# A change to a kernel

A Trainium2 kernel in Tile for eight cores. Each change is traced through the code before it is run; then its result is given, and at the end why.

## The inputs

From the reference program:

~~~python
kernel_name = 'mk_adj_resnorm_d4_adj_r2_b4bfcc'
~~~

The reference program's inputs, by name, type and shape, before any split over the cores:

~~~text
x: bfloat16 [128, 128, 128]
adj: bfloat16 [128, 128]
L0_gnn_Wg0: bfloat16 [128, 128]
L0_gnn_bg0: bfloat16 [128]
L0_gnn_Wg1: bfloat16 [128, 128]
L0_gnn_bg1: bfloat16 [128]
L0_gnn_Wih: bfloat16 [4, 512, 128]
L0_gnn_Whh: bfloat16 [4, 512, 128]
L0_gnn_bih: bfloat16 [4, 512]
L0_gnn_bhh: bfloat16 [4, 512]
L1_gnn_W: bfloat16 [128, 384]
L2_gnn_W1: bfloat16 [256, 128]
L2_gnn_b1: bfloat16 [256]
L2_gnn_g1: bfloat16 [256]
L2_gnn_be1: bfloat16 [256]
L2_gnn_W2: bfloat16 [128, 256]
L2_gnn_b2: bfloat16 [128]
L2_gnn_g2: bfloat16 [128]
L2_gnn_be2: bfloat16 [128]
L3_gnn_W: bfloat16 [3, 128, 128]
L3_gnn_bias: bfloat16 [128]
~~~

## The kernel

This version passes the check below. Lines that stand in the diff are not repeated here, as marked.

~~~python
from concourse import mybir, bass
from concourse.kernels.custom_comms.mesh import tile_mesh_allgather_device
bf = mybir.dt.bfloat16
f32 = mybir.dt.float32
A = mybir.ActivationFunctionType
O = mybir.AluOpType
X = mybir.AxisListType.X
GROUPS = [list(range(8))]
EPS = 1e-5
NEG = -1e30
def input_shard_spec():
    return {"x": (("core_a", "core_b", "hbm"), None, None)}
def kernel(tc, ins, outs):
    nc = tc.nc
    ins = {k: v[tuple(slice(None) for _ in v.shape)] for k, v in ins.items()}
    V, S, G, T = nc.vector, nc.scalar, nc.gpsimd, nc.tensor
    with (
# ... lines 18 to 56 stand in the diff
        nc.sync.dma_start(out=w1[:], in_=ins["L2_gnn_W1"].rearrange("(a c) d -> c a d", c=128))
        w2 = cp.tile([128, 256], bf, name="w2")
        nc.sync.dma_start(out=w2[:], in_=ins["L2_gnn_W2"])
        w3 = cp.tile([128, 3, 128], bf, name="w3")
        nc.sync.dma_start(out=w3[:], in_=ins["L3_gnn_W"].rearrange("k f o -> f k o"))
        bnp = cp.tile([6, 128], bf, name="bnp")
        nc.sync.dma_start(out=bnp[0:2, :], in_=ins["L2_gnn_g1"].rearrange("(a c) -> a c", c=128))
        nc.sync.dma_start(out=bnp[2:4, :], in_=ins["L2_gnn_be1"].rearrange("(a c) -> a c", c=128))
        nc.sync.dma_start(out=bnp[4:5, :], in_=ins["L2_gnn_g2"].unsqueeze(0))
        nc.sync.dma_start(out=bnp[5:6, :], in_=ins["L2_gnn_be2"].unsqueeze(0))
        b3 = cp.tile([1, 128], bf, name="b3")
# ... lines 68 to 114 stand in the diff
                V.tensor_scalar(dst, p3[:], 0.0, None, O.max)
# ... lines 116 to 205 stand in the diff
            for b in range(4):
                V.bn_stats(st[:, b, :], src4[:, b, :])
# ... lines 208 to 274 stand in the diff
                        o0 = (bb * 4 + h) * 33
                        T.matmul(po[:, o0 : o0 + 33], pT[h][:, b * 128 : (b + 1) * 128], va[:, b, h, :], start=(bb == 0 and h == 0), stop=(bb == 1 and h == 3))
                pov = po[:, 0:264].rearrange("p (a c) -> p a c", c=33)
                rc = wp.tile([128, 8], f32, name="rc")
# ... lines 279 to 285 stand in the diff
                    O.add,
# ... lines 287 to 333 stand in the diff
        V.memset(ones1[:], 1.0)
        an = cp.tile([128, 128], f32, name="an")
        anT = cp.tile([128, 128], f32, name="anT")
        V.tensor_tensor(an[:], adj[:], ident[:], O.add)
        V.tensor_tensor(anT[:], adjT[:], ident[:], O.add)
        ad = cp.tile([128, 128], f32, name="ad")
        V.tensor_tensor(ad[:], adj[:], ident[:], O.mult)
        dg = cp.tile([128, 4], f32, name="dg")
        V.reduce_sum(dg[:, 0:1], an[:], axis=X)
        V.reduce_sum(dg[:, 1:2], anT[:], axis=X)
        V.reduce_sum(dg[:, 2:3], ad[:], axis=X)
        deg = cp.tile([128, 1], f32, name="deg")
        V.tensor_tensor(deg[:], dg[:, 0:1], dg[:, 1:2], O.add)
        deg2 = cp.tile([128, 1], f32, name="deg2")
        V.tensor_tensor(deg2[:], deg[:], dg[:, 2:3], O.subtract)
        V.tensor_scalar(deg2[:], deg2[:], -1.0, None, O.add)
        dinv = cp.tile([128, 1], f32, name="dinv")
# ... lines 351 to 363 stand in the diff
        T.transpose(pw[:, 384:512], w2[:, 128:256], ident[:])
# ... lines 365 to 371 stand in the diff
        V.tensor_tensor(a3[:, 0, :], adjT[:], ident[:], O.mult)
        G.affine_select(out=a3[:, 1, :], in_=adjT[:], compare_op=O.is_gt, fill=0.0, base=0, pattern=[[-1, 128]], channel_multiplier=1)
# ... lines 374 to 391 stand in the diff
                V.bn_aggr(mv[:, k, :], stats[:, k, :, :].rearrange("p a b -> p (a b)"))
            snd = cp.tile([128, nh, 2], f32, name="snd" + tag)
            V.tensor_copy(snd[:, :, 0], mv[:, :, 0])
            V.tensor_tensor(snd[:, :, 1], mv[:, :, 0], mv[:, :, 0], O.mult)
            V.tensor_tensor(snd[:, :, 1], snd[:, :, 1], mv[:, :, 1], O.add)
            rcv = cp.tile([128, 8, nh * 2], f32, name="rcv" + tag)
            tile_mesh_allgather_device(
                tc, rcv[:], snd[:].rearrange("p a b -> p (a b)"), "R p f -> S p R f", replica_groups=GROUPS
            )
            sm = cp.tile([128, nh, 2], f32, name="sm" + tag)
            V.tensor_reduce(sm[:].rearrange("p a b -> p (a b)"), rcv[:].rearrange("p r f -> p f r"), X, O.add)
            V.tensor_scalar(sm[:], sm[:], 0.125, None, O.mult)
            ve = cp.tile([128, nh], f32, name="bve" + tag)
            V.tensor_tensor(ve[:], sm[:, :, 0], sm[:, :, 0], O.mult)
            V.tensor_tensor(ve[:], sm[:, :, 1], ve[:], O.subtract)
            V.tensor_scalar(ve[:], ve[:], 0.0, EPS, O.max, O.add)
            rs = cp.tile([128, nh], f32, name="brs" + tag)
            G.tensor_tensor(rs[:], ve[:], nhalf[:, 0:nh], O.pow)
            return mv, sm, rs
        mv1, sm1, rs1 = combine(st1, 2, "1")
        sc1 = cp.tile([128, 2], f32, name="sc1")
        V.tensor_tensor(sc1[:], rs1[:], bnc[:, 0:2], O.mult)
        bi1 = cp.tile([128, 2], f32, name="bi1")
        V.tensor_tensor(bi1[:], sm1[:, :, 0], sc1[:], O.mult)
        V.tensor_tensor(bi1[:], bnc[:, 2:4], bi1[:], O.subtract)
        nb1 = cp.tile([128, 2], f32, name="nb1")
        V.tensor_scalar(nb1[:], bi1[:], -1.0, None, O.mult)
        st2 = cp.tile([128, 1, 4, 6], f32, name="st2")
        oT = cp.tile([128, 16, 128], bf, name="oT")
        pos = []
        for q in range(4):
            hb = []
            for hf in range(2):
                pz = misc()
                T.matmul(pz[:], w1T[:, hf * 128 : (hf + 1) * 128], aT[:, 4 * q : 4 * q + 4, :].rearrange("p a b -> p (a b)"), start=True, stop=True)
                hq = wp.tile([128, 512], bf, name="hq", tag=f"hq{hf}")
                if hf == 0:
                    S.activation(hq[:], pz[:], A.Relu, bias=bi1[:, 0:1], scale=sc1[:, 0:1])
                else:
                    V.tensor_scalar(hq[:], pz[:], sc1[:, 1:2], nb1[:, 1:2], O.mult, O.max)
                hb.append(hq)
            po = misc()
            pos.append(po[:])
            for hf in range(2):
                T.matmul(pos[q], w2T[:, hf, :], hb[hf][:], start=(hf == 0), stop=(hf == 1))
            V.bn_stats(st2[:, 0, q, :], pos[q])
        mv2, sm2, rs2 = combine(st2, 1, "2")
        nlm = cp.tile([128, 1], f32, name="nlm")
        V.tensor_scalar(nlm[:], mv2[:, 0, 0:1], -1.0, None, O.mult)
        for q in range(4):
            S.activation(oT[:, 4 * q : 4 * q + 4, :].rearrange("p a b -> p (a b)"), pos[q], A.Identity, bias=nlm[:])
        sc2 = cp.tile([128, 1], f32, name="sc2")
        V.tensor_tensor(sc2[:], rs2[:], bnc[:, 4:5], O.mult)
        bi2 = cp.tile([128, 1], f32, name="bi2")
        V.tensor_tensor(bi2[:], sm2[:, :, 0], mv2[:, 0, 0:1], O.subtract)
        V.tensor_tensor(bi2[:], bi2[:], sc2[:], O.mult)
        V.tensor_tensor(bi2[:], bnc[:, 5:6], bi2[:], O.subtract)
        d2 = cp.tile([128, 128], bf, name="d2")
        V.tensor_scalar(d2[:], cen[:], sc2[:], None, O.mult)
        b2 = cp.tile([128, 128], bf, name="b2")
        V.tensor_copy(b2[:], bi2[:].to_broadcast([128, 128]))
        outb = cp.tile([128, 16, 128], bf, name="outb")
        every = cp.tile([128, 4, 8, 512], bf, name="every")
        for q in range(4):
            qs = slice(4 * q, 4 * q + 4)
            py = misc()
            T.matmul(py[:], ident[:], x2[:, qs, :].rearrange("p a b -> p (a b)"), start=True, stop=False)
            T.matmul(py[:], b2[:], cen4[:].rearrange("p a b -> p (a b)"), start=False, stop=False)
            for b in range(4):
                T.matmul(py[:, b * 128 : (b + 1) * 128], oT[:, 4 * q + b, :], d2[:], start=False, stop=(b == 3))
            py4 = py[:].rearrange("p (a b) -> p a b", b=128)
            mv, rstd = ln_stats(py4, "3")
            x3 = wp.tile([128, 4, 128], bf, name="x3")
            V.tensor_tensor(x3[:], py4, rstd[:].unsqueeze(2).to_broadcast([128, 4, 128]), O.mult)
            yk = wp.tile([128, 4, 3, 128], bf, name="yk")
            for bp in range(2):
                for bb in range(2):
                    pk = misc()
                    T.matmul(pk[:, 0:384], x3[:, bp * 2 + bb, :], a3[:].rearrange("p a b -> p (a b)"), start=True, stop=True)
                    eng = S.copy if bb == 0 else V.tensor_copy
                    eng(yk[:, 2 * bp + bb, :, :].rearrange("p k i -> p (k i)"), pk[:, 0:384])
            po = misc()
            T.matmul(po[:], ident[:], x3[:].rearrange("p a b -> p (a b)"), start=True, stop=False)
            T.matmul(po[:], ones1[:], b34[:].rearrange("p a b -> p (a b)"), start=False, stop=False)
            for b in range(4):
                for k in range(3):
                    T.matmul(po[:, b * 128 : (b + 1) * 128], yk[:, b, k, :], w3[:, k, :], start=False, stop=(b == 3 and k == 2))
            po4 = po[:].rearrange("p (a b) -> p a b", b=128)
            mv, rstd = ln_stats(po4, "4")
            nms = wp.tile([128, 4], f32, name="nms")
            V.tensor_tensor(nms[:], mv[:, :, 0], rstd[:], O.mult)
            V.tensor_scalar(nms[:], nms[:], -1.0, None, O.mult)
            for b in range(4):
                if b % 2 == 0:
                    S.activation(outb[:, 4 * q + b, :], po4[:, b, :], A.Identity, bias=nms[:, b : b + 1], scale=rstd[:, b : b + 1])
                else:
                    V.tensor_scalar(outb[:, 4 * q + b, :], po4[:, b, :], mv[:, b, 0:1], rstd[:, b : b + 1], O.subtract, O.mult)
            tile_mesh_allgather_device(
                tc, every[:, q, :, :], outb[:, qs, :].rearrange("p a b -> p (a b)"), "R p f -> S p R f", replica_groups=GROUPS
            )
            for r in range(8):
                (nc.sync, nc.scalar)[r % 2].dma_start(
                    out=outs[0][r * 16 + 4 * q : r * 16 + 4 * q + 4, :, :].rearrange("b t d -> t b d"),
                    in_=every[:, q, r, :].rearrange("p (a b) -> p a b", b=128),
                )
~~~

## The check

Each version is built for the chip and then run in the instruction-level simulator with its race detector on. The run must end, and the outputs must be finite and agree with the reference within bounds. A version can fail by a data race, a semaphore race, a deadlock, NaN or inf, wrong values, a read of memory that it has not written, or a refusal by the build. The simulator fills memory that was never written with NaN and refuses most reads of bytes that still belong to an earlier tile. Tile gives a tile its slot at its first write; tiles of one tag take their slots in the order in which the code first writes them, while other ready work may be reordered; a deadlock over slots is found when the kernel is built.

## Change 1, to the kernel above

~~~diff
--- before.py
+++ after.py
@@ -18,39 +18,48 @@
         tc.sbuf_pool(name="const", bufs=1) as cp,
         tc.sbuf_pool(name="work", bufs=2) as wp,
         tc.sbuf_pool(name="lp", bufs=1) as lp,
-        tc.sbuf_pool(name="w4", bufs=4) as w4,
-        tc.psum_pool(name="pm", bufs=8) as pm,
+        tc.psum_pool(name="pg", bufs=4) as pgp,
+        tc.psum_pool(name="pl", bufs=1) as plp,
     ):
+        def pgt(dt=f32, n=512):
+            return pgp.tile([128, n], dt, name="pg", tag="pg")
+        def plt(k, dt=f32, n=512):
+            return plp.tile([128, n], dt, name=f"pl{k}", tag=f"pl{k}")
+        turn = [0]
+        def pla(dt=f32, n=512):
+            turn[0] += 1
+            return plt(turn[0] % 4, dt, n)
         def misc(dt=f32, n=512):
-            return pm.tile([128, n], dt, name="misc", tag="misc")
+            turn[0] += 1
+            return pgt(dt, n) if turn[0] % 2 else plt(turn[0] // 2 % 4, dt, n)
         adj = cp.tile([128, 128], bf, name="adj")
         nc.sync.dma_start(out=adj[:], in_=ins["adj"])
         x = cp.tile([128, 16, 128], bf, name="x")
-        def load_x(q):
-            nc.sync.dma_start(
+        def load_x(eng, q):
+            eng.dma_start(
                 out=x[:, 4 * q : 4 * q + 4, :], in_=ins["x"][4 * q : 4 * q + 4].rearrange("b t d -> t b d")
             )
-        load_x(0)
+        load_x(nc.sync, 0)
         wg = cp.tile([128, 2, 128], bf, name="wg")
         bg = cp.tile([1, 2, 128], bf, name="bg")
         nc.scalar.dma_start(out=wg[:, 0, :], in_=ins["L0_gnn_Wg0"])
         nc.scalar.dma_start(out=bg[:, 0, :], in_=ins["L0_gnn_bg0"].unsqueeze(0))
-        nc.scalar.dma_start(out=bg[:, 1, :], in_=ins["L0_gnn_bg1"].unsqueeze(0))
-        nc.scalar.dma_start(out=wg[:, 1, :], in_=ins["L0_gnn_Wg1"])
         wih_d = ins["L0_gnn_Wih"].rearrange("p r h -> (p r) h")
         whh_d = ins["L0_gnn_Whh"].rearrange("p r h -> (p r) h")
+        nc.scalar.dma_start(out=wg[:, 1, :], in_=ins["L0_gnn_Wg1"])
+        nc.scalar.dma_start(out=bg[:, 1, :], in_=ins["L0_gnn_bg1"].unsqueeze(0))
         wi1 = cp.tile([128, 4, 128], bf, name="wi1")
-        nc.scalar.dma_start(out=wi1[:], in_=wih_d[0:512, :].rearrange("(g u) h -> u g h", u=128))
-        bl = cp.tile([16, 2, 128], bf, name="bl")
-        nc.scalar.dma_start(out=bl[:, 0, :], in_=ins["L0_gnn_bih"].rearrange("p (g u) -> (p g) u", u=128))
-        nc.scalar.dma_start(out=bl[:, 1, :], in_=ins["L0_gnn_bhh"].rearrange("p (g u) -> (p g) u", u=128))
-        load_x(1)
+        nc.sync.dma_start(out=wi1[:], in_=wih_d[0:512, :].rearrange("(u k) h -> u k h", k=4))
+        bl = cp.tile([8, 4, 128], bf, name="bl")
+        nc.scalar.dma_start(out=bl[0:4, :, :], in_=ins["L0_gnn_bih"].rearrange("p (g u) -> g p u", u=128))
+        nc.scalar.dma_start(out=bl[4:8, :, :], in_=ins["L0_gnn_bhh"].rearrange("p (g u) -> g p u", u=128))
+        load_x(nc.sync, 1)
         wih = cp.tile([128, 12, 128], bf, name="wih")
         whh = cp.tile([128, 12, 128], bf, name="whh")
-        load_x(2)
         nc.sync.dma_start(out=wih[:], in_=wih_d[512:2048, :].rearrange("(u k) h -> u k h", k=12))
-        load_x(3)
+        load_x(nc.sync, 2)
         nc.sync.dma_start(out=whh[:], in_=whh_d[512:2048, :].rearrange("(u k) h -> u k h", k=12))
+        load_x(nc.sync, 3)
         wqkv = cp.tile([128, 384], bf, name="wqkv")
         nc.sync.dma_start(out=wqkv[:], in_=ins["L1_gnn_W"])
         w1 = cp.tile([128, 2, 128], bf, name="w1")
@@ -68,47 +77,50 @@
         nc.sync.dma_start(out=b3[:], in_=ins["L3_gnn_bias"].unsqueeze(0))
         S.preload_act_table(A.Exp)
         ident = cp.tile([128, 128], bf, name="ident")
-        V.memset(ident[:], 0.0)
+        G.memset(ident[:], 0.0)
         G.affine_select(out=ident[:], in_=ident[:], compare_op=O.not_equal, fill=1.0, base=0, pattern=[[-1, 128]], channel_multiplier=1)
         onec = cp.tile([128, 1], bf, name="onec")
         V.memset(onec[:], 1.0)
         nhalf = cp.tile([128, 16], f32, name="nhalf")
         V.memset(nhalf[:], -0.5)
+        ind = cp.tile([8, 4, 512], bf, name="ind")
+        V.memset(ind[:], 0.0)
+        for base in (1, 5, -3):
+            G.affine_select(out=ind[:], in_=ind[:], compare_op=O.not_equal, fill=1.0, base=base, pattern=[[1, 4], [0, 512]], channel_multiplier=-1)
+        SLOT = {1: 0, 2: 1, 3: 2, 0: 3}
+        GATE = [1, 2, 3, 0]
         adjT = cp.tile([128, 128], bf, name="adjT")
-        pt = misc(bf, 1024)
+        pt = pgt(bf, 1024)
         T.transpose(pt[:, 0:128], adj[:], ident[:])
         V.tensor_copy(adjT[:], pt[:, 0:128])
         rs4 = cp.tile([1, 4, 128], bf, name="rs4")
-        pr = misc()
+        pr = pgt()
         T.matmul(pr[0:1, 0:128], onec[:], adjT[:], start=True, stop=True)
         V.tensor_copy(rs4[:], pr[0:1, 0:128].unsqueeze(1).to_broadcast([1, 4, 128]))
         bg4 = cp.tile([1, 4, 128], bf, name="bg4")
         V.tensor_copy(bg4[:], bg[:, 0, :].unsqueeze(1).to_broadcast([1, 4, 128]))
-        hT = [cp.tile([128, 8, 128], bf, name=f"hT{k}") for k in range(2)]
+        hT = [cp.tile([128, 4, 128], bf, name=f"hT{k}") for k in range(4)]
         def gcn(q):
-            p0 = misc()
+            p0 = pgt()
             for b in range(4):
                 T.matmul(p0[:, b * 128 : (b + 1) * 128], x[:, 4 * q + b, :], adjT[:], start=(b == 0), stop=(b == 3))
             a0 = wp.tile([128, 512], bf, name="a0")
             V.tensor_copy(a0[:], p0[:])
-            p1 = misc()
+            p1 = pgt()
             T.matmul(p1[:], rs4[:, 0, :], bg4[:].rearrange("p a b -> p (a b)"), start=True, stop=False)
             for b in range(4):
                 T.matmul(p1[:, b * 128 : (b + 1) * 128], a0[:, b * 128 : (b + 1) * 128], wg[:, 0, :], start=False, stop=(b == 3))
             h1 = wp.tile([128, 512], bf, name="h1")
-            if q < 2:
-                S.activation(h1[:], p1[:], A.Relu)
-            else:
-                V.tensor_scalar(h1[:], p1[:], 0.0, None, O.max)
-            p2 = misc()
+            S.activation(h1[:], p1[:], A.Relu)
+            p2 = pgt()
             for b in range(4):
                 T.matmul(p2[:, b * 128 : (b + 1) * 128], h1[:, b * 128 : (b + 1) * 128], adjT[:], start=(b == 0), stop=(b == 3))
             a1 = wp.tile([128, 512], bf, name="a1")
             V.tensor_copy(a1[:], p2[:])
-            p3 = misc()
+            p3 = pgt()
             T.matmul(p3[:], bg[:, 1, :], rs4[:].rearrange("p a b -> p (a b)"), start=True, stop=False)
             T.matmul(p3[:], wg[:, 1, :], a1[:], start=False, stop=True)
-            dst = hT[q // 2][:, 4 * (q % 2) : 4 * (q % 2) + 4, :].rearrange("p a b -> p (a b)")
+            dst = hT[q][:].rearrange("p a b -> p (a b)")
             if q < 2:
                 S.activation(dst, p3[:], A.Relu)
             else:
@@ -116,90 +128,99 @@
         wi1T = cp.tile([128, 4, 128], bf, name="wi1T")
         wihT = cp.tile([128, 12, 128], bf, name="wihT")
         whhT = cp.tile([128, 12, 128], bf, name="whhT")
-        bias = cp.tile([128, 16], f32, name="bias")
         def prep1():
-            p = misc(bf, 1024)
-            for g in range(4):
-                T.transpose(p[:, g * 128 : (g + 1) * 128], wi1[:, g, :], ident[:])
-            S.copy(wi1T[:].rearrange("p a b -> p (a b)"), p[:, 0:512])
-            pb = misc()
-            T.matmul(pb[:, 0:16], bl[:, 0, :], ident[0:16, 0:16], start=True, stop=False)
-            T.matmul(pb[:, 0:16], bl[:, 1, :], ident[0:16, 0:16], start=False, stop=True)
-            for g in range(4):
-                V.tensor_scalar(bias[:, g::4], pb[:, g:16:4], 1.0 if g == 2 else 0.5, None, O.mult)
+            V.tensor_scalar(blg[:], bl[:], gsc[:], None, O.mult)
+            p = pgt(bf, 1024)
+            for k in range(4):
+                T.transpose(p[:, k * 128 : (k + 1) * 128], wi1[:, k, :], ident[:])
+            S.copy(wi1T[:].rearrange("p a b -> p (a b)").rearrange("p (u k) -> p k u", k=4), p[:, 0:512].rearrange("p (a b) -> p a b", b=128))
+            V.tensor_scalar(wi1T[:, 2, :], wi1T[:, 2, :], 2.0, None, O.mult)
+        blg = cp.tile([8, 4, 128], bf, name="blg")
+        gsc = cp.tile([8, 1], f32, name="gsc")
+        V.memset(gsc[:], 1.0)
+        for base in (-2, -6):
+            G.affine_select(out=gsc[:], in_=gsc[:], compare_op=O.not_equal, fill=2.0, base=base, pattern=[[0, 1]], channel_multiplier=1)
         def prep2():
             for dst, src in ((wihT, wih), (whhT, whh)):
                 dv = dst[:].rearrange("p a b -> p (a b)").rearrange("p (u k) -> p k u", k=12)
                 for k0 in (0, 8):
                     n = min(8, 12 - k0)
-                    p = misc(bf, 1024)
+                    p = pgt(bf, 1024)
                     for j in range(n):
                         T.transpose(p[:, j * 128 : (j + 1) * 128], src[:, k0 + j, :], ident[:])
                     S.copy(dv[:, k0 : k0 + n, :], p[:, : n * 128].rearrange("p (a b) -> p a b", b=128))
-        def act_gate(out, ps, g, p):
-            S.activation(out, ps, A.Tanh, bias=bias[:, (p - 1) * 4 + g : (p - 1) * 4 + g + 1], scale=1.0 if g == 2 else 0.5)
-        def half_plus(eng, t):
-            eng.tensor_scalar(t, t, 0.5, 0.5, O.mult, O.add)
+                V.tensor_scalar(dst[:, 2::4, :], dst[:, 2::4, :], 2.0, None, O.mult)
         def ltile(n, name):
-            pool = wp if name[0:2] in ("c_", "hs") else lp
-            return pool.tile([128, n], bf, name=name, tag=name)
-        def lstm1(q):
-            hh = hT[q // 2][:, 4 * (q % 2) : 4 * (q % 2) + 4, :].rearrange("p a b -> p (a b)")
-            sfx = f"_{q % 2 + 2 * (q // 2)}"
-            gt = {}
-            for g in (0, 2, 3):
-                ps = misc()
-                T.matmul(ps[:], wi1T[:, g, :], hh, start=True, stop=True)
-                gt[g] = ltile(512, f"p{g}" + sfx)
-                act_gate(gt[g][:], ps[:], g, 1)
-            half_plus(V, gt[0][:])
-            half_plus(G, gt[3][:])
-            c = ltile(512, "pc" + sfx)
-            V.tensor_tensor(c[:], gt[0][:], gt[2][:], O.mult)
-            tcn = ltile(512, "pt" + sfx)
-            S.activation(tcn[:], c[:], A.Tanh)
-            V.tensor_tensor(hh, gt[3][:], tcn[:], O.mult)
-        def lstm(hf):
-            for p in range(2, 5):
-                nw = 128 // p
-                n = 8 * nw
-                cc = hs = None
-                for s in range(p):
-                    xin = hT[hf][:, :, s : s + p * (nw - 1) + 1 : p]
-                    order = [0, 2] + ([1] if s else []) + [3]
-                    gt = ltile(4 * 512, f"g_{hf}")
-                    slot = {0: 0, 1: 1, 3: 2, 2: 3}
-                    gv = {g: gt[:, slot[g] * n : slot[g] * n + n] for g in range(4)}
-                    ps = None
-                    per = 512 // n
-                    for j, g in enumerate(order):
-                        if j % per == 0:
-                            ps = misc()
-                        o = ps[:, (j % per) * n : (j % per) * n + n]
-                        kk = (p - 2) * 4 + g
-                        T.matmul(o.rearrange("p (a b) -> p a b", b=nw), wihT[:, kk, :], xin, start=(j % per == 0), stop=(s == 0), skip_group_check=True)
-                        if s:
-                            T.matmul(o, whhT[:, kk, :], hs[:, :n], start=False, stop=True, skip_group_check=True)
-                        act_gate(gv[g], o, g, p)
-                    half_plus(V, gt[:, 0 : (2 * n if s else n)])
-                    half_plus(G, gv[3])
-                    c = ltile(512, f"c_{hf}")
-                    if s == 0:
-                        V.tensor_tensor(c[:, :n], gv[0], gv[2], O.mult)
-                    else:
-                        ig = ltile(512, f"ig_{hf}")
-                        V.tensor_tensor(ig[:, :n], gv[0], gv[2], O.mult)
-                        fc = ltile(512, f"fc_{hf}")
-                        V.tensor_tensor(fc[:, :n], gv[1], cc[:, :n], O.mult)
-                        V.tensor_tensor(c[:, :n], fc[:, :n], ig[:, :n], O.add)
-                    cc = c
-                    tcn = ltile(512, f"tc_{hf}")
-                    S.activation(tcn[:, :n], c[:, :n], A.Tanh)
-                    if s < p - 1:
-                        hs = ltile(512, f"hs_{hf}")
-                        V.tensor_tensor(hs[:, :n], gv[3], tcn[:, :n], O.mult)
-                    else:
-                        V.tensor_tensor(xin, gv[3].rearrange("p (a b) -> p a b", b=nw), tcn[:, :n].rearrange("p (a b) -> p a b", b=nw), O.mult)
+            return lp.tile([128, n], bf, name=name, tag=name)
+        def gates(q, p, s, xin, hs, n, gt, ps, slots):
+            k0, m = slots[0], len(slots)
+            lo = ps[:, : m * n]
+            shape = lambda a: a.rearrange("p (a b) -> p a b", b=n // 4)
+            T.matmul(lo.rearrange("p (m n) -> p m n", n=n), blg[:, p - 1, :], ind[:, k0 : k0 + m, :n], start=True, stop=False, skip_group_check=True)
+            for j, sl in enumerate(slots):
+                o = ps[:, j * n : j * n + n]
+                kk = (p - 2) * 4 + GATE[sl]
+                w = wi1T[:, GATE[sl], :] if p == 1 else wihT[:, kk, :]
+                T.matmul(shape(o), w, xin, start=False, stop=(s == 0), skip_group_check=True)
+            if s:
+                for j, sl in enumerate(slots):
+                    T.matmul(ps[:, j * n : j * n + n], whhT[:, (p - 2) * 4 + GATE[sl], :], hs, start=False, stop=True, skip_group_check=True)
+            S.activation(gt[:, k0 * n : (k0 + m) * n], lo, A.Tanh, scale=0.5)
+        def lstm(q, p):
+            nw = 128 // p
+            n = 4 * nw
+            C = hs = None
+            for s in range(p):
+                xin = hT[q][:, :, s : s + p * (nw - 1) + 1 : p]
+                gt = ltile(2048, f"gt{q}")
+                order = list(range(0 if s else 1, 4))
+                per = 512 // n
+                for j in range(0, len(order), per):
+                    gates(q, p, s, xin, hs, n, gt, plt(q) if j == 0 else pgt(), order[j : j + per])
+                gv = [gt[:, k * n : k * n + n] for k in range(4)]
+                G.tensor_scalar(gv[2], gv[2], 0.5, 0.5, O.mult, O.add)
+                Cn = wp.tile([128, 512], bf, name=f"C{q}", tag=f"C{q}")[:, :n]
+                if s == 0:
+                    V.scalar_tensor_tensor(Cn, gv[3], 1.0, gv[1], O.add, O.mult)
+                else:
+                    u = ltile(256, f"u{q}")[:, :n]
+                    w = ltile(256, f"w{q}")[:, :n]
+                    V.scalar_tensor_tensor(u, gv[0], 1.0, C, O.add, O.mult)
+                    V.scalar_tensor_tensor(w, gv[3], 1.0, gv[1], O.add, O.mult)
+                    V.scalar_tensor_tensor(Cn, u, 0.5, w, O.mult, O.add)
+                C = Cn
+                tcn = ltile(512, f"tc{q}")[:, :n]
+                S.activation(tcn, C, A.Tanh, scale=0.5)
+                if s < p - 1:
+                    hs = wp.tile([128, 256], bf, name=f"hs{q}", tag=f"hs{q}")[:, :n]
+                    V.tensor_tensor(hs, gv[2], tcn, O.mult)
+                else:
+                    V.tensor_tensor(xin, gv[2].rearrange("p (a b) -> p a b", b=nw), tcn.rearrange("p (a b) -> p a b", b=nw), O.mult)
+        cen = cp.tile([128, 128], bf, name="cen")
+        xm = cp.tile([128, 16], f32, name="xm")
+        xc = cp.tile([128, 16, 128], bf, name="xc")
+        mask4 = cp.tile([128, 4, 128], bf, name="mask4")
+        maskT4 = cp.tile([128, 4, 128], bf, name="maskT4")
+        sel = cp.tile([128, 4, 128], bf, name="sel")
+        nm = [cp.tile([128, 128], bf, name=f"nm{k}") for k in range(2)]
+        vaug = [cp.tile([128, 4, 4, 33], bf, name=f"vaug{k}") for k in range(2)]
+        def prep_attn():
+            V.tensor_scalar(cen[:], ident[:], -1.0 / 128, None, O.add)
+            for m, a, nme in ((mask4, adj, "mk0"), (maskT4, adjT, "mk1")):
+                mk = cp.tile([128, 128], bf, name=nme)
+                V.tensor_scalar(mk[:], a[:], 0.0, NEG, O.is_equal, O.mult)
+                V.tensor_copy(m[:], mk[:].unsqueeze(1).to_broadcast([128, 4, 128]))
+            G.memset(sel[:], 0.0)
+            for h in range(4):
+                G.affine_select(out=sel[:], in_=sel[:], compare_op=O.not_equal, fill=1.0, base=-32 * h, pattern=[[-1, 4], [0, 128]], channel_multiplier=1)
+            for k in range(2):
+                G.memset(nm[k][:], 0.0)
+                G.memset(vaug[k][:], 1.0)
+        def center(q):
+            ks = slice(4 * q, 4 * q + 4)
+            V.tensor_reduce(xm[:, ks], x[:, ks, :], X, O.add)
+            G.tensor_scalar(xm[:, ks], xm[:, ks], -1.0 / 128, None, O.mult)
+            G.tensor_tensor(xc[:, ks, :], x[:, ks, :], xm[:, ks].unsqueeze(2).to_broadcast([128, 4, 128]), O.add)
         def ln_stats(src4, name):
             st = wp.tile([128, 4, 6], f32, name="st", tag="st" + name)
             mv = wp.tile([128, 4, 2], f32, name="mv", tag="mv" + name)
@@ -208,67 +229,76 @@
             for b in range(4):
                 V.bn_aggr(mv[:, b, :], st[:, b, :])
             ve = wp.tile([128, 4], f32, name="ve", tag="ve" + name)
-            V.tensor_scalar(ve[:], mv[:, :, 1], EPS, None, O.add)
+            G.tensor_scalar(ve[:], mv[:, :, 1], EPS, None, O.add)
             rstd = wp.tile([128, 4], f32, name="rstd", tag="rstd" + name)
             G.tensor_tensor(rstd[:], ve[:], nhalf[:, 0:4], O.pow)
             return mv, rstd
         x2 = cp.tile([128, 16, 128], bf, name="x2")
+        aT = cp.tile([128, 16, 128], bf, name="aT")
+        st1 = cp.tile([128, 2, 4, 6], f32, name="st1")
         def attn(q):
+            P = pla if q == 2 else pgt
             qs = slice(4 * q, 4 * q + 4)
-            py = misc()
+            py = P()
             T.matmul(py[:], ident[:], xc[:, qs, :].rearrange("p a b -> p (a b)"), start=True, stop=False)
             for b in range(4):
-                T.matmul(py[:, b * 128 : (b + 1) * 128], hT[q // 2][:, 4 * (q % 2) + b, :], cen[:], start=False, stop=(b == 3))
+                T.matmul(py[:, b * 128 : (b + 1) * 128], hT[q][:, b, :], cen[:], start=False, stop=(b == 3))
             py4 = py[:].rearrange("p (a b) -> p a b", b=128)
             mv, rstd = ln_stats(py4, "1")
             x1 = wp.tile([128, 4, 128], bf, name="x1")
             V.tensor_tensor(x1[:], py4, rstd[:].unsqueeze(2).to_broadcast([128, 4, 128]), O.mult)
-            px = misc(bf, 1024)
+            yield
+            px = P(bf, 1024)
             for b in range(4):
                 T.transpose(px[:, b * 128 : (b + 1) * 128], x1[:, b, :], ident[:])
             x1T = wp.tile([128, 512], bf, name="x1T")
             V.tensor_copy(x1T[:], px[:, 0:512])
             qk = []
             for j in range(2):
-                pq = misc()
+                pq = P()
                 T.matmul(pq[:], wqkv[:, j * 128 : (j + 1) * 128], x1T[:], start=True, stop=True)
                 qt = wp.tile([128, 512], bf, name="qk", tag=f"qk{j}")
                 S.copy(qt[:], pq[:])
                 qk.append(qt)
-            pv = misc()
+            pv = P()
             for b in range(4):
                 T.matmul(pv[:, b * 128 : (b + 1) * 128], x1T[:, b * 128 : (b + 1) * 128], wqkv[:, 256:384], start=(b == 0), stop=(b == 3))
             va = vaug[q % 2]
             S.copy(va[:].rearrange("p a b c -> p (a b) c")[:, :, 0:32], pv[:].rearrange("p (a c) -> p a c", c=32))
-            nm = wp.tile([128, 16], bf, name="nm")
-            for h in range(4):
-                r = slice(32 * h, 32 * h + 32)
-                ps = misc()
+            yield
+            def scores(m4, l, r, more):
+                ps = [P() for _ in range(4)]
+                for h in range(4):
+                    T.matmul(ps[h][:], ident[:], m4[:].rearrange("p a b -> p (a b)"), start=True, stop=False, skip_group_check=True)
                 for b in range(4):
                     bs = slice(b * 128, (b + 1) * 128)
-                    T.matmul(ps[:, bs], qk[0][r, bs], qk[1][r, bs], start=(b == 0), stop=False)
-                T.matmul(ps[:], ident[:], mask4[:].rearrange("p a b -> p (a b)"), start=False, stop=True)
-                V.tensor_reduce(nm[:, 4 * h : 4 * h + 4], ps[:].rearrange("p (b j) -> p b j", j=128), X, O.max, negate=True)
-            pn = misc(bf, 1024)
-            T.transpose(pn[0:16, 0:128], nm[:], ident[:])
-            nt = nmT[q % 2]
-            V.tensor_copy(nt[0:16, :], pn[0:16, 0:128])
+                    for h in range(4):
+                        hr = slice(32 * h, 32 * h + 32)
+                        T.matmul(ps[h][:, bs], l[hr, bs], r[hr, bs], start=False, stop=not more, skip_group_check=True)
+                return ps
+            nmq = nm[q % 2]
+            for h, ps in enumerate(scores(mask4, qk[0], qk[1], False)):
+                V.tensor_reduce(nmq[:, 32 * h : 32 * h + 4], ps[:].rearrange("p (b j) -> p b j", j=128), X, O.max, negate=True)
+            yield
+            pn = P(bf, 1024)
+            T.transpose(pn[:, 0:128], nmq[:], ident[:])
+            nt = wp.tile([128, 128], bf, name="nt")
+            V.tensor_copy(nt[:], pn[:, 0:128])
+            ps = scores(maskT4, qk[1], qk[0], True)
+            for b in range(4):
+                bs = slice(b * 128, (b + 1) * 128)
+                for h in range(4):
+                    hr = slice(32 * h, 32 * h + 32)
+                    T.matmul(ps[h][:, bs], sel[hr, b, :], nt[hr, :], start=False, stop=True, skip_group_check=True)
             pT = []
             for h in range(4):
-                r = slice(32 * h, 32 * h + 32)
-                ps = misc()
-                for b in range(4):
-                    bs = slice(b * 128, (b + 1) * 128)
-                    T.matmul(ps[:, bs], qk[1][r, bs], qk[0][r, bs], start=(b == 0), stop=False)
-                T.matmul(ps[:], ident[:], maskT4[:].rearrange("p a b -> p (a b)"), start=False, stop=False)
-                for b in range(4):
-                    T.matmul(ps[:, b * 128 : (b + 1) * 128], sel[:, h * 4 + b, :], nt[:], start=False, stop=(b == 3))
                 t = wp.tile([128, 512], bf, name="pT", tag=f"pT{h}")
-                S.activation(t[:], ps[:], A.Exp, scale=32.0**-0.5)
+                S.activation(t[:], ps[h][:], A.Exp, scale=32.0**-0.5)
                 pT.append(t)
+            yield
             y2 = wp.tile([128, 4, 128], bf, name="y2")
             for bp in range(2):
-                po = misc()
+                po = P()
                 for bb in range(2):
                     b = bp * 2 + bb
                     for h in range(4):
@@ -279,7 +309,7 @@
                 V.reciprocal(rc[:], pov[:, :, 32])
                 at = wp.tile([128, 8, 32], bf, name="at")
                 V.tensor_tensor(at[:], pov[:, :, 0:32], rc[:].unsqueeze(2).to_broadcast([128, 8, 32]), O.mult)
-                V.tensor_tensor(
+                (V if q == 3 else G).tensor_tensor(
                     y2[:, 2 * bp : 2 * bp + 2, :].rearrange("p a b -> p (a b)"),
                     at[:].rearrange("p a b -> p (a b)"),
                     x1[:, 2 * bp : 2 * bp + 2, :].rearrange("p a b -> p (a b)"),
@@ -287,47 +317,34 @@
                 )
             mv, rstd = ln_stats(y2[:], "2")
             for b in range(4):
-                V.tensor_scalar(x2[:, 4 * q + b, :], y2[:, b, :], mv[:, b, 0:1], rstd[:, b : b + 1], O.subtract, O.mult)
+                (G if q < 3 and b < 2 else V).tensor_scalar(x2[:, 4 * q + b, :], y2[:, b, :], mv[:, b, 0:1], rstd[:, b : b + 1], O.subtract, O.mult)
+            yield
+            pg = P()
+            for b in range(4):
+                T.matmul(pg[:, b * 128 : (b + 1) * 128], x2[:, 4 * q + b, :], ahT[:], start=(b == 0), stop=(b == 3))
+            aq = aT[:, 4 * q : 4 * q + 4, :].rearrange("p a b -> p (a b)")
+            S.copy(aq, pg[:])
+            for hf in range(2):
+                pz = P()
+                T.matmul(pz[:], w1T[:, hf * 128 : (hf + 1) * 128], aq, start=True, stop=True)
+                V.bn_stats(st1[:, hf, q, :], pz[:])
+            yield
         gcn(0)
         prep1()
-        lstm1(0)
+        lstm(0, 1)
         gcn(1)
-        lstm1(1)
+        lstm(1, 1)
         prep2()
-        lstm(0)
-        cen = cp.tile([128, 128], bf, name="cen")
-        V.tensor_scalar(cen[:], ident[:], -1.0 / 128, None, O.add)
-        xs = cp.tile([128, 16], f32, name="xs")
-        xm = cp.tile([128, 16], f32, name="xm")
-        xc = cp.tile([128, 16, 128], bf, name="xc")
-        for k in range(2):
-            ks = slice(8 * k, 8 * k + 8)
-            V.tensor_reduce(xs[:, ks], x[:, ks, :], X, O.add)
-            V.tensor_scalar(xm[:, ks], xs[:, ks], -1.0 / 128, None, O.mult)
-            G.tensor_tensor(xc[:, ks, :], x[:, ks, :], xm[:, ks].unsqueeze(2).to_broadcast([128, 8, 128]), O.add)
-        mask4 = cp.tile([128, 4, 128], bf, name="mask4")
-        maskT4 = cp.tile([128, 4, 128], bf, name="maskT4")
-        for m, a, nme in ((mask4, adj, "mk0"), (maskT4, adjT, "mk1")):
-            mk = cp.tile([128, 128], bf, name=nme)
-            V.tensor_scalar(mk[:], a[:], 0.0, NEG, O.is_equal, O.mult)
-            V.tensor_copy(m[:], mk[:].unsqueeze(1).to_broadcast([128, 4, 128]))
-        sel = cp.tile([128, 16, 128], bf, name="sel")
-        G.memset(sel[:], 0.0)
-        G.affine_select(out=sel[:], in_=sel[:], compare_op=O.not_equal, fill=1.0, base=0, pattern=[[-1, 16], [0, 128]], channel_multiplier=1)
-        nmT = [cp.tile([128, 128], bf, name=f"nmT{k}") for k in range(2)]
-        vaug = [cp.tile([128, 4, 4, 33], bf, name=f"vaug{k}") for k in range(2)]
-        for k in range(2):
-            G.memset(nmT[k][:], 0.0)
-            G.memset(vaug[k][:], 1.0)
-        attn(0)
-        attn(1)
         gcn(2)
-        lstm1(2)
+        lstm(2, 1)
         gcn(3)
-        lstm1(3)
-        lstm(1)
-        attn(2)
-        attn(3)
+        lstm(3, 1)
+        for q in range(4):
+            for p in (2, 3, 4):
+                lstm(q, p)
+        prep_attn()
+        for q in range(4):
+            center(q)
         cen4 = cp.tile([128, 4, 128], bf, name="cen4")
         V.tensor_copy(cen4[:], cen[:].unsqueeze(1).to_broadcast([128, 4, 128]))
         ones1 = cp.tile([1, 128], bf, name="ones1")
@@ -351,13 +368,13 @@
         G.tensor_tensor(dinv[:], deg2[:], nhalf[:, 0:1], O.pow)
         t1 = cp.tile([128, 128], bf, name="t1")
         V.tensor_scalar(t1[:], an[:], dinv[:], None, O.mult)
-        pa = misc(bf, 1024)
+        pa = pgt(bf, 1024)
         T.transpose(pa[:, 0:128], t1[:], ident[:])
         ahT = cp.tile([128, 128], bf, name="ahT")
         V.tensor_scalar(ahT[:], pa[:, 0:128], dinv[:], None, O.mult)
         w1T = cp.tile([128, 256], bf, name="w1T")
         w2T = cp.tile([128, 2, 128], bf, name="w2T")
-        pw = misc(bf, 1024)
+        pw = pgt(bf, 1024)
         T.transpose(pw[:, 0:128], w1[:, 0, :], ident[:])
         T.transpose(pw[:, 128:256], w1[:, 1, :], ident[:])
         T.transpose(pw[:, 256:384], w2[:, 0:128], ident[:])
@@ -365,7 +382,7 @@
         V.tensor_copy(w1T[:], pw[:, 0:256])
         V.tensor_copy(w2T[:].rearrange("p a b -> p (a b)"), pw[:, 256:512])
         bnc = cp.tile([128, 6], f32, name="bnc")
-        pn = misc(bf, 1024)
+        pn = pgt(bf, 1024)
         T.transpose(pn[:, 0:6], bnp[:], ident[0:6, 0:6])
         V.tensor_copy(bnc[:], pn[:, 0:6])
         a3 = cp.tile([128, 3, 128], bf, name="a3")
@@ -374,18 +391,11 @@
         G.affine_select(out=a3[:, 2, :], in_=adjT[:], compare_op=O.is_gt, fill=0.0, base=0, pattern=[[1, 128]], channel_multiplier=-1)
         b34 = cp.tile([1, 4, 128], bf, name="b34")
         V.tensor_copy(b34[:], b3[:].unsqueeze(1).to_broadcast([1, 4, 128]))
-        aT = cp.tile([128, 16, 128], bf, name="aT")
-        st1 = cp.tile([128, 2, 4, 6], f32, name="st1")
-        for q in range(4):
-            pg = misc()
-            for b in range(4):
-                T.matmul(pg[:, b * 128 : (b + 1) * 128], x2[:, 4 * q + b, :], ahT[:], start=(b == 0), stop=(b == 3))
-            aq = aT[:, 4 * q : 4 * q + 4, :].rearrange("p a b -> p (a b)")
-            S.copy(aq, pg[:])
-            for hf in range(2):
-                pz = misc()
-                T.matmul(pz[:], w1T[:, hf * 128 : (hf + 1) * 128], aq, start=True, stop=True)
-                V.bn_stats(st1[:, hf, q, :], pz[:])
+        run = [attn(q) for q in range(4)]
+        for t in range(9):
+            for q in range(4):
+                if 0 <= t - q < 6:
+                    next(run[q])
         def combine(stats, nh, tag):
             mv = cp.tile([128, nh, 2], f32, name="bmv" + tag)
             for k in range(nh):
~~~

### Trace

1. Hunks in order.
   - Pools: `w4` and `pm` (8 banks) go. `pg` (bufs 4) and `pl` (bufs 1, tags `pl0`..`pl3`) arrive. `misc` alternates between them through the shared counter `turn`; `pla` also advances `turn`.
   - Loads: reordered; `wi1`, `bl` reshaped.
   - Constants: `ident` memset moves to GpSimd; `ind`, `SLOT`, `GATE` added; `hT` becomes four tiles.
   - `gcn`: PSUM from `pgt`.
   - LSTM: rewritten with `blg`, `gsc`, `gates`, tags `gt{q}`, `C{q}`, `hs{q}`, `u{q}`, `w{q}`, `tc{q}`, PSUM `plt(q)`.
   - `prep_attn`, `center`: moved, new `sel` and `nm`.
   - `attn`: becomes a generator with six yields; `P` is `pla` for q=2, else `pgt`; the graph-conv statistics move inside.
   - Driver: LSTM calls, then nine skewed rounds of `next(run[q])`.
   - Preps of `ahT`, `w1T`, `bnc`: `pgt`.

2. PSUM space: 4 slots of `pg` plus 4 tags of one slot make 8 banks. A bf16 tile of 1024 columns is 2 KiB, one bank. All 8 banks exist, so the space closes.

3. Constants. `ind[p,k]` gets 1 where base − p + k = 0. Base 1 gives p = k+1 (1,2,3,4), base 5 gives p = k+5 (5..8, cut at 7), base −3 gives p = k−3 (0 at k=3). Row 4 at k=3 is the bhh row of gate 0, also from base 1; rows 1..3 and 5..7 are gates 1..3. Row 0 at k=3 is bih gate 0. This matches `GATE = [1, 2, 3, 0]`. `gsc` gets 2.0 at rows 2 and 6, the cell gate, consistent with `scale=0.5` in the Tanh. `blg` and `gsc` are created in the code before `prep1()` is called, so the closure resolves.

4. LSTM arithmetic at s=0: slots 1..3, per = 512 // n. For p=1, n=512, so per is 1 and three tiles go to `plt(q)`, `pgt`, `pgt`. For p=2, n=256, per=2. Slot 3 is (1+tanh) for gate 0, slot 1 the cell gate; C is twice the cell, undone by `scale=0.5`. For s>0, 0.5·(1+t_f)·C + (1+t_i)·g is again twice the cell. Each PSUM tile is read by its own activation before the next use of its tag. The algebra holds.

5. Generator schedule. `if 0 <= t - q < 6` runs stage t−q of q in round t. Stage 0 writes `x1`; stage 1 writes `va`; stage 2 writes `nmq`; stage 3 makes `pT`; stage 4 reads `va` and `x1` for `y2`; stage 5 does the statistics. Q=0 runs its stage 4 at t=4, q=1 at t=5, q=2 starts at t=2.

6. Question: do two buffers carry values that live from stage 0 or 1 to stage 4?
   - `va = vaug[q % 2]`: q=0 writes `vaug[0]` at t=1. Q=2 writes the same `vaug[0]` at t=3. Q=0 reads it at t=4, in `T.matmul(..., va[:, b, h, :], ...)`. In code order that read follows q=2's write, so it depends on it and takes the V of q=2.
   - `x1 = wp.tile([128, 4, 128], bf, name="x1")` has two slots. Q=0 takes one at t=0, q=1 the other at t=1. Q=2's first write at t=2 needs the slot of q=0 or that of q=1, whose last reads are the `y2` additions at t=4 and t=5.

7. Joining these for the slot of q=0: `x1`(2) waits for the `y2` addition of q=0. That addition needs `at`, which needs `po` of q=0, which reads `vaug[0]` after the `S.copy` of q=2. That copy reads `pv`, made from `x1T`(2), made from `px`, which transposes `x1`(2). The chain closes on itself: x1(2) → x1T(2) → va(2) → po(0) → at(0) → y2(0) → release of x1(0) → x1(2). Reordering cannot break it, since every link is a data dependency or the slot release; nor does the slot of q=1 come free, since its `po` reads `vaug[1]` after the `S.copy` of q=3, which needs x1(3), and the tiles of tag `x1` take their slots in the order in which the code first writes them. This is a deadlock over slots.

8. Other carried names: `qk0`/`qk1` of q=0 are last read at stage 3, t=3, in the loop before q=2 writes its own in that round, so two slots suffice. `nm[q % 2]` is written at stage 2 and read at stage 3, q=2's write at t=4 coming after q=0's read at t=3. `pT` lives from stage 3 to stage 4. These are clear.

9. Second question: the later `pos` tiles. `pla` calls in `attn(2)`: py 1, px 1, pq 2, pv 1, scores 4, pn 1, scores 4, po 2, pg 1, pz 2, in total 19. No `misc` runs before the batch-norm loop, so its turns are 20..31:
   - q=0: pz 20 in `pl2`, pz 21 in `pg`, po 22 in `pl3`.
   - q=1: pz 23 `pg`, pz 24 `pl0`, po 25 `pg`.
   - q=2: pz 26 `pl1`, pz 27 `pg`, po 28 `pl2`.
   - q=3: pz 29 `pg`, pz 30 `pl3`, po 31 `pg`.
   
   Turn 30 wants `pl3`, which has one slot, still held by `pos[0]`. Its last read is `S.activation(oT..., pos[q], A.Identity, bias=nlm[:])`. `nlm` comes from `combine(st2, 1, "2")`, whose `bn_aggr` needs the `bn_stats` of q=3. That needs `pos[3]`, which needs `hb[1]` from the tile of turn 30. A second cycle, independent of the first.

10. Operands: `nt[hr, :]` and `sel[hr, b, :]` share a 32-row range, and `sel` holds ones at partition 32h+b, the rows where `nmq` columns 32h+b land. Legal and consistent.

11. Weighing. The wrong V in `vaug[0]` could only show as wrong values if the program ran, but the slot cycle of step 7 comes first and holds on every schedule; step 9 adds another certain cycle. The build is expected to stop with a deadlock over tile slots, before any simulation.

Verdict before the run: it deadlocks (chance of passing: 2 in 100).

### Result

The version deadlocked.

~~~text
concourse.bass_interp.DeadlockException: Deadlock detected!
Tile x1_1400 (needed by I-1401, InstTensorTensor from kernel.py::249) is waiting for a slot of tag 'x1' (without tag= or offset=, a tile's tag is its name) of pool 'work' (bufs=2); all of that tag's slots are held by x1_1286, x1_1329.
If the tiles on a line above must be live at the same time, raise bufs= for their tag or give some of them another tag.
Core 0, ins I-1483, InstMatmult from kernel.py::253 deadlocked waiting for instruction I-1401, InstTensorTensor from kernel.py::249 to complete in instruction I-1483
Core 0, ins I-1484, InstMatmult from kernel.py::253 deadlocked waiting for instruction I-1401, InstTensorTensor from kernel.py::249 to complete in instruction I-1484
Core 0, ins I-1484, InstMatmult from kernel.py::253 deadlocked waiting for instruction I-1483, InstMatmult from kernel.py::253 to start in instruction I-1484
Core 0, ins I-1485, InstMatmult from kernel.py::253 deadlocked waiting for instruction I-1483, InstMatmult from kernel.py::253 to start in instruction I-1485
Core 0, ins I-1486, InstMatmult from kernel.py::253 deadlocked waiting for instruction I-1484, I
~~~

## Trying a fix

Steps 6 and 7 found it: `x1_1400` is q=2's tile, `x1_1286` and `x1_1329` those of q=0 and q=1. Rounds 0 to 3 write four `x1` before round 4's read, so each q needs its own `x1` and `vaug`. Step 9's `pos` tiles need fixed banks.

~~~diff
--- before.py
+++ after.py
@@ -204,5 +204,5 @@
         sel = cp.tile([128, 4, 128], bf, name="sel")
         nm = [cp.tile([128, 128], bf, name=f"nm{k}") for k in range(2)]
-        vaug = [cp.tile([128, 4, 4, 33], bf, name=f"vaug{k}") for k in range(2)]
+        vaug = [cp.tile([128, 4, 4, 33], bf, name=f"vaug{k}") for k in range(4)]
         def prep_attn():
             V.tensor_scalar(cen[:], ident[:], -1.0 / 128, None, O.add)
@@ -216,4 +216,5 @@
             for k in range(2):
                 G.memset(nm[k][:], 0.0)
+            for k in range(4):
                 G.memset(vaug[k][:], 1.0)
         def center(q):
@@ -246,5 +247,5 @@
             py4 = py[:].rearrange("p (a b) -> p a b", b=128)
             mv, rstd = ln_stats(py4, "1")
-            x1 = wp.tile([128, 4, 128], bf, name="x1")
+            x1 = cp.tile([128, 4, 128], bf, name=f"x1_{q}")
             V.tensor_tensor(x1[:], py4, rstd[:].unsqueeze(2).to_broadcast([128, 4, 128]), O.mult)
             yield
@@ -264,5 +265,5 @@
             for b in range(4):
                 T.matmul(pv[:, b * 128 : (b + 1) * 128], x1T[:, b * 128 : (b + 1) * 128], wqkv[:, 256:384], start=(b == 0), stop=(b == 3))
-            va = vaug[q % 2]
+            va = vaug[q]
             S.copy(va[:].rearrange("p a b c -> p (a b) c")[:, :, 0:32], pv[:].rearrange("p (a c) -> p a c", c=32))
             yield
@@ -433,5 +434,5 @@
             hb = []
             for hf in range(2):
-                pz = misc()
+                pz = pgt()
                 T.matmul(pz[:], w1T[:, hf * 128 : (hf + 1) * 128], aT[:, 4 * q : 4 * q + 4, :].rearrange("p a b -> p (a b)"), start=True, stop=True)
                 hq = wp.tile([128, 512], bf, name="hq", tag=f"hq{hf}")
@@ -441,5 +442,5 @@
                     V.tensor_scalar(hq[:], pz[:], sc1[:, 1:2], nb1[:, 1:2], O.mult, O.max)
                 hb.append(hq)
-            po = misc()
+            po = plt(q)
             pos.append(po[:])
             for hf in range(2):
~~~

Four `x1` and four `vaug` tiles remove the cycle through q=2, and no V is overwritten before its read. The long-lived `pos` tiles hold `pl0` to `pl3`, while `pz` turns over in `pg`. SBUF grows by 2048 + 2112 bytes per partition, which likely fits. What remains is a wrong value or race in the rewritten LSTM or scores that the deadlock hid; their algebra recounts correctly, so passing is likely. Chance of passing: 85 in 100.

The patched version passed the check.

The run confirms that the build finishes and the check passes with all six hunks together; no hunk was run alone, nor was the patched version run on a chip. "each q needs its own `x1` and `vaug`" is false for `vaug`: in round 4 q=0 reads before q=3 writes, so three suffice. Nor does the code show that `x1` needs four: with three slots and no `vaug` shared, the `x1` of q=3 would need only one earlier slot to come free, for example after the `y2` addition of q=0. That addition needs no data of q=3, and its `po` tiles come before the `px` of q=3 in tag `pg`, so it can be ordered first. Neither smaller count was run. The patch cures the fault and keeps the skewed rounds; it gives up `misc` in the batch-norm loop and 4160 bytes per partition.

## Why change 1 failed

The deciding rule is Tile's: a slot is freed only after all accessors of its tile, and a read takes the last write before it in code order. The original kernel ran `attn(0)` and `attn(1)` to the end before the next two, which protected both the two `x1` slots and `vaug[q % 2]`. The same rule governs the one-slot `pl` tags of step 9, since each `pos` tile outlives its loop.

On a chip. The build stops while the instructions are being ordered, so no program exists and nothing reaches a chip.

The trace in hindsight. The forecast was right. Steps 5, 6 and 7 decided it and hold: the stage times, two `x1` slots, `vaug[q % 2]`, and the read at t=4 behind the copy at t=3.

Step 9's second cycle follows from the printed code: 19 `pla` calls put turn 30 in `pl3`, which `pos[0]` holds. The printed message reports only the wait for `x1`, so no run shows this cycle. The patched version does not have it, because `pz = pgt()` and `po = plt(q)` give every `pos[q]` its own tag. The wrong V of step 11 was not run either, and it is gone with `va = vaug[q]`.

To carry over. When straight calls become skewed generator stages, list for each tile carried across a yield how many instances are alive at once, and compare that with its bufs and with any `q % 2` buffer. Then check whether the read that frees a slot depends on a later instance's write.
